# A change to a kernel

A Trainium2 kernel in Tile for eight cores. Each change is traced through the code before it is run; then its result is given, and at the end why.

## The inputs

From the reference program:

~~~python
kernel_name = 'mk_conv_seq_d1_conv_nchw512_be1c3b'
_drawn_inputs = setup_float32
def setup_float32(seed: int = 0):
    np.random.seed(seed)
    _w = jnp.asarray
    def _rec_inputs():
        import jax
        import jax.numpy as jnp
        _gk = jax.random.key(0)
        x = 7.22e-05 + 1 * jax.random.normal(jax.random.fold_in(_gk, 1), (16, 512, 32, 32), jnp.float32)
        return x
    x = _rec_inputs()
    def _L0_conv_setup():
        import jax, jax.numpy as jnp
        import numpy as np
        EPS_W = 0.0001
        EPS_PIX = 1e-08
        B_CONTRIB = 0.3
        def normalize_weight(w, eps=EPS_W):
            O = w.shape[0]
            fan_in = w.size // O
            wf = w.reshape(O, fan_in)
            n = jnp.linalg.norm(wf, axis=1, keepdims=True)
            alpha = np.float32(np.sqrt(1.0 / fan_in, dtype=np.float32))
            return (wf / (eps + alpha * n)).reshape(w.shape)
        def pixnorm(x, eps=EPS_PIX):
            return x / jnp.sqrt(jnp.mean(x * x, axis=-1, keepdims=True) + eps)
        key = jax.random.key(0)
        k1, k2, k3 = jax.random.split(key, 3)
        B, C, H, W = (16, 512, 32, 32)
        x = jax.random.normal(k1, (B, C, H, W), dtype=jnp.float32)
        w_proj = jax.random.normal(k2, (3 * C, C, 1, 1), dtype=jnp.float32)
        w_out = jax.random.normal(k3, (C, C, 1, 1), dtype=jnp.float32)
        return {'x': x, 'w_proj': w_proj, 'w_out': w_out}
    _L0_conv_all = _L0_conv_setup()
    _L0_conv_in = {k: v for k, v in _L0_conv_all.items() if k in ('w_proj', 'w_out', )}
    del _L0_conv_all
    return {
        "x": x,
        "L0_conv_w_proj": _L0_conv_in["w_proj"],
        "L0_conv_w_out": _L0_conv_in["w_out"],
    }
def setup_float32(seed=0):
    import zlib
    import numpy as np
    out = dict(_drawn_inputs(seed))
    spreads = {}
    factors = {}
    for name, (base, spread) in spreads.items():
        noise = np.random.default_rng([zlib.crc32(name.encode()), seed]).standard_normal(out[name].shape)
        drawn = base * np.exp(spread * noise) if base else spread * noise
        out[name] = jnp.asarray(drawn.astype(out[name].dtype))
    for name, factor in factors.items():
        out[name] = (out[name] * factor).astype(out[name].dtype)
    return out
def setup_inputs():
    return {k: jnp.asarray(v).astype(jnp.bfloat16) for k, v in setup_float32(0).items()}
~~~

## The kernel

This version passes the check below.

~~~python
import heapq
import math
from collections import deque
from concourse import mybir, bass
from concourse.libnrt import PhysicalAddress, get_dma_mask_from_physical, logical_to_physical_core_id
from concourse.masks import make_identity
BF = mybir.dt.bfloat16
F32 = mybir.dt.float32
ACT = mybir.ActivationFunctionType
ALU = mybir.AluOpType
ET = mybir.EngineType
AX = mybir.AxisListType
NB, CT, NP, NQ, N = 2, 4, 4, 4, 1024
WIN, NST, NMM = 2, 2, 4
HOR, SLACK, BAL, YU = 9.0, 1600.0, 5000.0, 2.2
ORDER = [(0, p, q) for p in range(2) for q in range(NQ)]
ORDER += [(0, p, q) for p in range(2, NP) for q in range(2)]
ORDER += [(0, 2, 2), (0, 2, 3), (1, 0, 0), (0, 3, 2), (1, 1, 0), (0, 3, 3), (1, 0, 1), (1, 2, 0), (1, 3, 0)]
ORDER += [(1, p, 1) for p in range(1, NP)] + [(1, p, q) for q in range(2, NQ) for p in range(NP)]
EPS_W, EPS_PIX, B_C = 1e-4, 1e-8, 0.3
A_C = 1.0 - B_C
DIV = math.sqrt(A_C * A_C + B_C * B_C)
def input_shard_spec():
    return {"x": (("core_a", "core_b", "hbm"), None, None, None)}
def kernel(tc, ins, outs):
    nc = tc.nc
    x, wp, wo, out = ins["x"], ins["L0_conv_w_proj"], ins["L0_conv_w_out"], outs[0]
    PE, V, S, G = nc.tensor, nc.vector, nc.scalar, nc.gpsimd
    xv = x[:, :, :, :].rearrange("b (t p) h w -> b p t (h w)", p=128)
    ov = out[:, :, :, :].rearrange("b (t p) h w -> b t p (h w)", p=128)
    ovr = out[:, :, :, :].rearrange("(r b) c h w -> b r c (h w)", b=NB)
    wpv = wp[:, :, :, :].rearrange("(p e t d) c u v -> e d p t (c u v)", p=NP, e=2, t=3, d=64)
    wov = wo[:, :, :, :].rearrange("(t p) c u v -> p t (c u v)", p=128)
    events = [(0, 0, 4, 0, 512), (0, 0, 4, 512, 512), (1, 0, 4, 0, 256), (1, 0, 4, 256, 256), (1, 0, 4, 512, 256),
              (1, 0, 2, 768, 256), (1, 2, 2, 768, 256)]
    from contextlib import ExitStack
    with ExitStack() as es:
        pool = lambda name, bufs, **k: es.enter_context(tc.tile_pool(name=name, bufs=bufs, **k))
        cp = pool("const", 1)
        dp = pool("dram", 1, space=bass.MemoryType.DRAM)
        wk = pool("work", 3)
        qkp = pool("qk", 6)
        ppool = pool("probs", 5)
        ps_s = pool("ps_s", NST, space=bass.MemoryType.PSUM)
        ps_m = pool("ps_m", NMM, space=bass.MemoryType.PSUM)
        land = [dp.tile([7, nt, 128, nf], BF, name=f"land{i}") for i, (b, t0, nt, f0, nf) in enumerate(events)]
        ys = [cp.tile([128, nt, nf], BF, name=f"y{i}") for i, (b, t0, nt, f0, nf) in enumerate(events)]
        cc = es.enter_context(tc.collective(
            replica_groups=[list(range(8))], shared_outs=[l[:] for l in land], sems=len(events)))
        es.enter_context(tc.manual_schedule(engines={ET.PE, ET.Pool, ET.DVE, ET.Activation}))
        wr = cp.tile([128, NP, 3, 512], BF, name="wr")
        wor = cp.tile([128, CT, 512], BF, name="wor")
        xs = [cp.tile([128, CT, N], BF, name=f"x{b}") for b in range(NB)]
        for e, q in ((0, nc.sync), (1, nc.scalar)):
            q.dma_start(out=wr[e * 64:e * 64 + 64, 0], in_=wpv[e][:, 0])
        for f, q in ((0, nc.sync), (512, nc.scalar)):
            q.dma_start(out=xs[0][:, :, f:f + 512], in_=xv[0][:, :, f:f + 512])
        for p in range(1, NP):
            for e in range(2):
                nc.sync.dma_start(out=wr[e * 64:e * 64 + 64, p], in_=wpv[e][:, p])
        nc.sync.dma_start(out=wor[:], in_=wov)
        nc.sync.dma_start(out=xs[1][:], in_=xv[1])
        ident = cp.tile([128, 128], BF, name="ident")
        make_identity(nc, ident[:])
        epsc = cp.tile([128, 1], F32, name="epsc")
        G.memset(epsc[:], EPS_PIX)
        S.preload_act_table_set("natural_log_exp_and_others")
        warm = cp.tile([128, 512], BF, name="warm")
        V.memset(warm[:], 0.0)
        pw = ps_s.tile([128, 2, 2, 256], F32, name="st")
        for i in range(10):
            PE.matmul(pw[:, i % 2].rearrange("p a b -> p (a b)"), warm[:, 0:128], warm[:], start=True, stop=True)
        ev, seq = [], [0]
        free, ready = dict(ACT=0.0, DVE=0.0, POOL=0.0), dict(ACT=[], DVE=[], POOL=[])
        done, mm, nm = {}, [0.0] * NMM, [0]
        def push(t, chain):
            if chain:
                seq[0] += 1
                heapq.heappush(ev, (t, seq[0], chain))
        def drain_events(t):
            while True:
                best = (ev[0][0], "") if ev else (1e30, "")
                for eng, q in ready.items():
                    while q and q[0][3][0] is None:
                        heapq.heappop(q)
                    if q:
                        best = min(best, (max(free[eng], q[0][4]), eng)) if len(q) == 1 else \
                            min(best, (max(free[eng], min(z[4] for z in q)), eng))
                if best[0] > t:
                    return
                if best[1] == "":
                    t0, _, chain = heapq.heappop(ev)
                    opts, mark = chain[0][:2]
                    if isinstance(opts, (int, float)):
                        push(t0 + opts, chain[1:])
                        continue
                    prio = chain[0][2] if len(chain[0]) > 2 else 1
                    box = [chain]
                    for o in opts:
                        seq[0] += 1
                        heapq.heappush(ready[o[0]], (prio, seq[0], o, box, t0))
                    continue
                now, eng = best
                prio, _, (_, dur, emit), box, t0 = heapq.heappop(ready[eng])
                chain, box[0] = box[0], None
                e = free[eng] = max(now, t0) + dur
                emit()
                if chain[0][1] is not None:
                    chain[0][1](e)
                push(e + 60, chain[1:])
        def dn(*name):
            return lambda e: done.__setitem__(name, e + 100)
        def fr(*name):
            k = nm[0] % NMM
            nm[0] += 1
            mm[k] = 1e17
            def mark(e):
                mm[k] = e + 60
                if name:
                    done[name] = e + 100
            return mark
        wnorm = cp.tile([128, 16], F32, name="wnorm")
        wscale = cp.tile([128, 16], F32, name="wscale")
        wT = [cp.tile([128, CT, 384], BF, name=f"wT{p}") for p in range(NP)]
        woT = [cp.tile([128, CT, 128], BF, name=f"woT{c}") for c in range(CT)]
        def w_prep(srcs, col, mul, names, t0):
            n, left, ws_ = len(srcs), [len(srcs)], wscale[:, col:col + len(srcs)]
            def square(i, act):
                sq = wk.tile([128, 512], BF, name="wsq")
                acc = wnorm[:, col + i:col + i + 1]
                if act:
                    S.activation(sq[:], srcs[i], ACT.Square, accum_out=acc)
                else:
                    V.scalar_tensor_tensor(out=sq[:], in0=srcs[i], scalar=1.0, in1=srcs[i], op0=ALU.mult, op1=ALU.mult,
                                           accum_out=acc)
            def root():
                S.activation(ws_, wnorm[:, col:col + n], ACT.Ln)
                S.activation(ws_, ws_, ACT.Exp, scale=0.5)
            def inv():
                V.tensor_scalar(ws_, ws_, EPS_W * math.sqrt(512.0), 1.0 / mul, op0=ALU.add, op1=ALU.mult)
                V.reciprocal(ws_, ws_)
            def scale(i):
                scaled[names[i]] = wk.tile([128, 512], BF, name="ws", bufs=6)
                V.tensor_scalar(scaled[names[i]][:], srcs[i], wscale[:, col + i:col + i + 1], None, op0=ALU.mult)
            def last(e):
                left[0] -= 1
                if not left[0]:
                    push(e + 60, [([("ACT", 200, root)], None), ([("DVE", 200, inv)], None)] +
                         [([("DVE", 260, lambda i=i: scale(i))], dn("s", *names[i])) for i in range(n)])
            for i in range(n):
                push(t0, [([("ACT", 620, lambda i=i: square(i, True)), ("DVE", 600, lambda i=i: square(i, False))], last)])
        scaled = {}
        def w_transpose(name, dst):
            pt = ps_m.tile([128, CT, 128], BF, name="pt", tag="mm")
            for c in range(CT):
                PE.transpose(pt[:, c, :], scaled[name][:, c * 128:c * 128 + 128], ident[:])
            return [([("DVE", 331, lambda: V.tensor_copy(dst, pt[:])), ("ACT", 500, lambda: S.copy(dst, pt[:]))], fr(*name), 0)]
        qkv = {}
        def qkv_proj(b, p, t):
            if t == 0:
                d = dict(
                    raw=wk.tile([128, 8, 384], BF, name="raw"), ve=qkp.tile([128, 8, 2, 65], BF, name="ve"),
                    qkT=qkp.tile([128, 2, N], BF, name="qkT"), ms=wk.tile([128, 8, 6], F32, name="ms"),
                    r=wk.tile([128, 8, 6], BF, name="r"), qkn=wk.tile([128, 8, 256], BF, name="qkn"))
                qkv[b, p] = d
                G.memset(d["ve"][:, :, :, 64:65], 1.0)
            d = qkv[b, p]
            raw, ms, r = d["raw"], d["ms"], d["r"]
            pm = ps_m.tile([128, 384], F32, name="pm", tag="mm")
            for c in range(CT):
                PE.matmul(pm[:], xs[b][:, c, t * 128:t * 128 + 128], wT[p][:, c, :], start=c == 0, stop=c == CT - 1)
            chain = [([("DVE", 465, lambda: V.tensor_copy(raw[:, t, :], pm[:])),
                       ("ACT", 500, lambda: S.copy(raw[:, t, :], pm[:]))], fr(), 0)]
            if t % 2:
                two = raw[:, t - 1:t + 1, :]
                sq = [None]
                def square(act):
                    sq[0] = wk.tile([128, 2, 384], BF, name="sq")
                    if act:
                        S.activation(sq[0][:], two, ACT.Square)
                    else:
                        G.tensor_tensor(sq[0][:], two, two, op=ALU.mult)
                chain.append(([("ACT", 750, lambda: square(True)), ("POOL", 1600, lambda: square(False))], None))
                chain.append(([("DVE", 865, lambda: V.tensor_reduce(
                    ms[:, t - 1:t + 1, :], sq[0][:].rearrange("p t (s d) -> p t s d", d=64), axis=AX.X, op=ALU.add))],
                    dn("R", b, p, t)))
            if t % 4 == 3:
                hs = slice(t - 3, t + 1)
                rw = raw[:, hs, :].rearrange("p t (s d) -> p t s d", d=64)
                def root():
                    ln = wk.tile([128, 4, 6], F32, name="ln")
                    S.activation(ln[:], ms[:, hs, :], ACT.Ln, bias=epsc[:, 0:1], scale=1.0 / 64)
                    S.activation(r[:, hs, :], ln[:], ACT.Exp, scale=-0.5)
                def qk_(eng):
                    eng.tensor_tensor(d["qkn"][:, hs, :].rearrange("p t (s d) -> p t s d", d=64), rw[:, :, 0:4, :],
                                      r[:, hs, 0:4].unsqueeze(3).to_broadcast([128, 4, 4, 64]), op=ALU.mult)
                def v_():
                    G.tensor_tensor(d["ve"][:, hs, :, 0:64], rw[:, :, 4:6, :],
                                    r[:, hs, 4:6].unsqueeze(3).to_broadcast([128, 4, 2, 64]), op=ALU.mult)
                chain.append(([("ACT", 400, root)], None))
                chain.append(([("POOL", 1900, lambda: qk_(G)), ("DVE", 1140, lambda: qk_(V))], dn("A", b, p, t)))
                chain.append(([("POOL", 1000, v_)], dn("V", b, p, t // 4)))
            return chain
        def qkv_transpose(b, p, h):
            d = qkv[b, p]
            pt = ps_m.tile([128, 2, 512], BF, name="pt", tag="mm")
            for s_ in range(2):
                for i in range(4):
                    PE.transpose(pt[:, s_, i * 128:i * 128 + 128], d["qkn"][:, h * 4 + i, s_ * 128:s_ * 128 + 128], ident[:])
            return [([("DVE", 600, lambda: V.tensor_copy(d["qkT"][:, :, h * 512:h * 512 + 512], pt[:])),
                  ("ACT", 960, lambda: S.copy(d["qkT"][:, :, h * 512:h * 512 + 512], pt[:]))], fr("T", b, p, h), 0)]
        probs = {}
        def scores(u, jj):
            b, p, q = u
            if jj == 0:
                probs[u] = ppool.tile([128, 4, 2, 2, 256], BF, name="P")
            qkT = qkv[b, p]["qkT"]
            st = ps_s.tile([128, 2, 2, 256], F32, name="st")
            for k in range(2):
                j = 2 * jj + k
                for e in range(2):
                    sl = slice(e * 64, e * 64 + 64)
                    PE.matmul(st[:, e, k, :], qkT[sl, 1, j * 128:j * 128 + 128], qkT[sl, 0, q * 256:q * 256 + 256],
                              start=True, stop=True)
            return st
        def exps(u, jj, st):
            S.activation(probs[u][:, jj], st[:], ACT.Exp, scale=0.125)
        oall = {}
        oT = [cp.tile([128, NQ, NP, 256], BF, name=f"oT{b}") for b in range(NB)]
        po_ = {}
        def av(u, j0=0, j1=8):
            b, p, q = u
            P, ve = probs[u], qkv[b, p]["ve"]
            if j0 == 0:
                po_[u] = ps_m.tile([128, 2, 2, 65], F32, name="po", tag="mm"), fr("AV", u)
            po, mark = po_[u]
            for e in range(2):
                for i in range(2):
                    for j in range(j0, j1):
                        PE.matmul(po[:, i, e, :], P[:, j // 2, e, j % 2, i * 128:i * 128 + 128], ve[:, j, e, :],
                                  start=(j == 0 if j1 - j0 == 8 else j == e == i == 0),
                                  stop=(j == 7 if j1 - j0 == 8 else j == 7 and e == i == 1))
            if j1 < 8:
                return []
            def norm():
                oall[u] = wk.tile([128, 2, 2, 64], BF, name="oall", bufs=5)
                rl = wk.tile([128, 2, 2], F32, name="rl")
                V.reciprocal(rl[:], po[:, :, :, 64])
                V.tensor_tensor(oall[u][:], po[:, :, :, 0:64], rl[:].unsqueeze(3).to_broadcast([128, 2, 2, 64]), op=ALU.mult)
            return [([("DVE", 450, norm)], mark, 0)]
        def o_transpose(us):
            pt = ps_m.tile([128, len(us), 256], BF, name="pt", tag="mm")
            for k, u in enumerate(us):
                for i in range(2):
                    PE.transpose(pt[:, k, i * 128:i * 128 + 128], oall[u][:, i].rearrange("p e d -> p (e d)"), ident[:])
            b, p, q = us[0]
            if len(us) == 1:
                dst, src = oT[b][:, q, p, :], pt[:, 0, :]
            elif us[1][2] == q:
                dst, src = oT[b][:, q, p:p + 2, :], pt[:]
            else:
                dst, src = oT[b][:, q:q + 2, p, :], pt[:]
            m = fr()
            def mark(e):
                m(e)
                for u in us:
                    done["OT", u] = e + 100
            return [([("DVE", 70 + 131 * len(us), lambda: V.tensor_copy(dst, src)),
                      ("ACT", 130 + 215 * len(us), lambda: S.copy(dst, src))], mark, 0)]
        pm_ = {}
        def out_proj(b, q, ch, p0=0, p1=NP):
            if p0 == 0:
                pm_[b, q, ch] = ps_m.tile([128, 2, 256], F32, name="pm", tag="mm"), fr("Y", b, q, ch)
            pm, mark = pm_[b, q, ch]
            for c in range(2):
                for p in range(p0, p1):
                    PE.matmul(pm[:, c, :], woT[2 * ch + c][:, p, :], oT[b][:, q, p, :], start=p == 0 and (p1 - p0 == NP or c == 0),
                              stop=p == NP - 1 and (p1 - p0 == NP or c == 1))
            if p1 < NP:
                return []
            for n, (eb, t0, nt, f0, nf) in enumerate(events):
                if eb == b and t0 <= 2 * ch < t0 + nt and f0 <= q * 256 < f0 + nf:
                    break
            dst = ys[n][:, 2 * ch - t0:2 * ch - t0 + 2, q * 256 - f0:q * 256 - f0 + 256]
            def res():
                V.scalar_tensor_tensor(out=dst, in0=xs[b][:, 2 * ch:2 * ch + 2, q * 256:q * 256 + 256], scalar=A_C / DIV,
                                       in1=pm[:], op0=ALU.mult, op1=ALU.add)
            chain = [([("DVE", 598, res)], mark, 0)]
            if 2 * ch + 2 == t0 + nt and q * 256 + 256 == f0 + nf:
                m0 = mark
                chain[0] = (chain[0][0], lambda e: (m0(e), print("EVENT", n, e, flush=True)), 0)
                if n < len(events) - 2:
                    chain.append(([("POOL", 500, lambda: send(n))], None))
                    chain.append((10000 if n < 2 else 6000, None))
                    chain.append(([("POOL", 500, lambda: receive(n))], None))
                elif n == len(events) - 1:
                    chain.append(([("POOL", 500, last_pieces)], None))
            return chain
        first = [True]
        def store_own(n, q):
            b, t0, nt, f0, nf = events[n]
            q.dma_start(out=ov[b, t0:t0 + nt, :, f0:f0 + nf].rearrange("t p f -> p t f"), in_=ys[n][:])
        def store_others(n, q, arm):
            b, t0, nt, f0, nf = events[n]
            ld, sem = land[n], cc.sems[n]
            tot = 0
            for rr in range(1, 8):
                ph = logical_to_physical_core_id(arm.logical + rr, 0)
                tot += get_dma_mask_from_physical(ph, arm.pa.phys).bit_count()
            cc.wait_inc(sem, tot, acquire=[ld[:]])
            q.dma_start(out=ovr[b, 1:8, t0 * 128:(t0 + nt) * 128, f0:f0 + nf], in_=ld.rearrange("r t p f -> r (t p) f"))
        def remote(n, arm):
            r = arm.logical % 8
            pa = PhysicalAddress.from_phys(logical_to_physical_core_id(arm.logical - r, 0))
            mask = get_dma_mask_from_physical(arm.pa.phys, pa.phys)
            cc.remote_dma(land[n][r - 1].rearrange("t p f -> p t f"), ys[n][:], remote_sem=cc.sems[n],
                          pid=pa.pnc, routing_id=pa.rid, dma_engine_mask=mask)
        def send(n):
            for arm in tc.SwitchCoreId([ET.Pool, ET.SP], n=128):
                if arm.logical % 8 == 0:
                    if first[0]:
                        cc.wait_entry_barrier(synchronizes=[land[n][:]])
                    store_own(n, nc.sync)
                else:
                    remote(n, arm)
            first[0] = False
        def receive(n):
            for arm in tc.SwitchCoreId([ET.Pool, ET.SP], n=128):
                if arm.logical % 8 == 0:
                    store_others(n, nc.sync, arm)
        def last_pieces():
            n = len(events) - 2
            for arm in tc.SwitchCoreId([ET.Pool, ET.SP, ET.Activation], n=128):
                if arm.logical % 8 == 0:
                    store_own(n, nc.sync)
                    store_own(n + 1, nc.scalar)
                    store_others(n, nc.sync, arm)
                    store_others(n + 1, nc.scalar, arm)
                else:
                    remote(n, arm)
                    remote(n + 1, arm)
        units = ORDER
        pos = {u: n for n, u in enumerate(units)}
        first_use = {}
        for n, (b, p, q) in enumerate(units):
            first_use.setdefault((b, p), n)
        work = []
        def add(urg, cost, needs, name, emit):
            work.append((urg, len(work), cost, needs, name, emit))
        for (b, p), n in first_use.items():
            if b == 0:
                for t in range(3):
                    add(n - 8.0, 264, [("s", "w", p, t)], ("w", p, t),
                        lambda p=p, t=t: w_transpose(("w", p, t), wT[p][:, :, t * 128:t * 128 + 128]))
            for t in range(8):
                add(n - 6 + 0.4 * t - 9 * (n == 0), 790, [("w", p, t) for t in range(3)], ("A", b, p, t),
                    lambda b=b, p=p, t=t: qkv_proj(b, p, t))
            for h in range(2):
                add(n - 2.5 - 9 * (n == 0), 528, [("A", b, p, 4 * h + 3)], ("T", b, p, h), lambda b=b, p=p, h=h: qkv_transpose(b, p, h))
        for c in range(CT):
            add(13, 264, [("s", "wo", c)], ("wo", c), lambda c=c: w_transpose(("wo", c), woT[c][:]))
        end = units[-1]
        for n, u in enumerate(units):
            b, p, q = u
            need = [("V", b, p, 0), ("V", b, p, 1)]
            if u == end:
                add(n + 1.5, 792, [("P3", u)] + need, ("AVA", u), lambda u=u: av(u, 0, 6))
                add(n + 1.6, 264, [("P", u)], ("AVB", u), lambda u=u: av(u, 6, 8))
            else:
                add(n + 1.6, 1056, [("P", u)] + need, ("AV", u), lambda u=u: av(u))
        pairs = [[(0, p, q), (0, p, q + 1)] for p in range(NP) for q in (0, 2)]
        pairs += [[(1, p, q), (1, p + 1, q)] for q in range(NQ) for p in (0, 2)]
        pairs[-1:] = [[u] for u in pairs[-1]]
        for us in pairs:
            add(max(pos[u] for u in us) + 2.6, 132 * len(us), [("AV", u) for u in us], ("OT", us), lambda us=us: o_transpose(us))
        for b in range(NB):
            for q in range(NQ):
                last = max(pos[b, p, q] for p in range(NP))
                for ch in range(2):
                    w = [("wo", c) for c in range(2 * ch, 2 * ch + 2)]
                    f = lambda *a, b=b, q=q, ch=ch: out_proj(b, q, ch, *a)
                    if (b, q) == (1, NQ - 1):
                        add(last + 1.55, 788, [("OT", (b, p, q)) for p in range(NP - 1)] + w, ("YA", b, q, ch), lambda f=f: f(0, NP - 1))
                        add(last + 3.2, 263, [("OT", (b, NP - 1, q))], ("YB", b, q, ch), lambda f=f: f(NP - 1, NP))
                    else:
                        add(last + YU, 1050, [("OT", (b, p, q)) for p in range(NP)] + w, ("Y", b, q, ch), f)
        work.sort(key=lambda w: w[:2])
        st_free, ns, backlog, act_end = [0.0] * NST, 0, [0], [0.0]
        tiles = deque((u, jj) for u in units for jj in range(4))
        for p, t0 in enumerate((3500.0, 7000.0, 22000.0, 40000.0)):
            w_prep([wr[:, p, t_, :] for t_ in range(3)], 3 * p, 1.0, [("w", p, t_) for t_ in range(3)], t0)
        w_prep([wor[:, c, :] for c in range(CT)], 12, B_C / DIV, [("wo", c) for c in range(CT)], 55000.0)
        t = 5000.0
        while work or tiles:
            drain_events(t)
            cur = pos[tiles[0][0]] if tiles else 99
            def start(need):
                return max([done.get(z, 1e18) for z in need], default=0.0)
            def pick(t, cur):
                for i, w in enumerate(work):
                    if w[0] > cur + HOR:
                        break
                    if start(w[3]) <= t and (w[4][0] in ("AVB", "YB") or mm[nm[0] % NMM] <= t):
                        return i
                return None
            if tiles:
                n, tl = 0, list(tiles)[:WIN]
                for i, (u, jj) in enumerate(tl):
                    b, p, q = u
                    need = [("T", b, p, 0), ("T", b, p, 1)]
                    if jj == 0 and pos[u] >= 5:
                        need.append(("AV", units[pos[u] - 5]))
                    if start(need) <= t and st_free[(ns + i) % NST] <= t + 108:
                        n += 1
                    else:
                        break
                hungry = max(act_end[0] - t, 0) + 904 * backlog[0] < SLACK
                rem = sum(w[2] for w in work) + (263 + 108) * len(tiles)
                want = min(len(tl), WIN if rem > 904 * len(tiles) + BAL else 1)
                if n >= want and (hungry or pick(t, cur) is None):
                    t += 108
                    for i in range(n):
                        u, jj = tiles.popleft()
                        print("MODEL", 4, t, "S", u, jj, flush=True)
                        st = scores(u, jj)
                        t += 263
                        backlog[0] += 1
                        def mark(e, u=u, jj=jj, k=ns % NST):
                            st_free[k] = e + 100
                            backlog[0] -= 1
                            act_end[0] = e
                            if jj >= 2:
                                done["P3" if jj == 2 else "P", u] = e + 150
                        st_free[ns % NST] = 1e17
                        ns += 1
                        push(t + 150, [([("ACT", 904, lambda u=u, jj=jj, st=st: exps(u, jj, st))], mark, 0)])
                    t += 108
                    continue
            best = pick(t, cur)
            if best is None:
                t += 25
                if t > 1e6:
                    raise RuntimeError(f"no work can start: {[w[4] for w in work[:8]]} {tiles}")
                continue
            urg, _, cost, needs, name, emit = work.pop(best)
            print("MODEL", dict(w=4, wo=4, A=4, T=8, AV=32, AVA=24, AVB=8, OT=2 * (len(name[1]) if name[0] == "OT" else 0), Y=8, YA=6, YB=2)[name[0]], t, name, flush=True)
            t += cost
            push(t + 60, emit())
        drain_events(1e9)
~~~

## The check

Each version is built for the chip and then run in the instruction-level simulator with its race detector on. The run must end, and the outputs must be finite and agree with the reference within bounds. A version can fail by a data race, a semaphore race, a deadlock, NaN or inf, wrong values, a read of memory that it has not written, or a refusal by the build. The simulator fills memory that was never written with NaN and refuses most reads of bytes that still belong to an earlier tile. Tile gives a tile its slot at its first write; tiles of one tag take their slots in the order in which the code first writes them, while other ready work may be reordered; a deadlock over slots is found when the kernel is built.

## Change 1, to the kernel above

~~~diff
--- before.py
+++ after.py
@@ -18,6 +18,7 @@
 ORDER += [(0, 2, 2), (0, 2, 3), (1, 0, 0), (0, 3, 2), (1, 1, 0), (0, 3, 3), (1, 0, 1), (1, 2, 0), (1, 3, 0)]
 ORDER += [(1, p, 1) for p in range(1, NP)] + [(1, p, q) for q in range(2, NQ) for p in range(NP)]
 EPS_W, EPS_PIX, B_C = 1e-4, 1e-8, 0.3
+SAFE = 160.0
 A_C = 1.0 - B_C
 DIV = math.sqrt(A_C * A_C + B_C * B_C)
 def input_shard_spec():
@@ -39,8 +40,8 @@
         cp = pool("const", 1)
         dp = pool("dram", 1, space=bass.MemoryType.DRAM)
         wk = pool("work", 3)
-        qkp = pool("qk", 6)
-        ppool = pool("probs", 5)
+        qkp = pool("qk", 8)
+        ppool = pool("probs", 4)
         ps_s = pool("ps_s", NST, space=bass.MemoryType.PSUM)
         ps_m = pool("ps_m", NMM, space=bass.MemoryType.PSUM)
         land = [dp.tile([7, nt, 128, nf], BF, name=f"land{i}") for i, (b, t0, nt, f0, nf) in enumerate(events)]
@@ -126,7 +127,7 @@
         def w_prep(srcs, col, mul, names, t0):
             n, left, ws_ = len(srcs), [len(srcs)], wscale[:, col:col + len(srcs)]
             def square(i, act):
-                sq = wk.tile([128, 512], BF, name="wsq")
+                sq = wk.tile([128, 512], BF, name="wsq", bufs=1)
                 acc = wnorm[:, col + i:col + i + 1]
                 if act:
                     S.activation(sq[:], srcs[i], ACT.Square, accum_out=acc)
@@ -140,7 +141,7 @@
                 V.tensor_scalar(ws_, ws_, EPS_W * math.sqrt(512.0), 1.0 / mul, op0=ALU.add, op1=ALU.mult)
                 V.reciprocal(ws_, ws_)
             def scale(i):
-                scaled[names[i]] = wk.tile([128, 512], BF, name="ws", bufs=6)
+                scaled[names[i]] = wk.tile([128, 512], BF, name="ws", bufs=4)
                 V.tensor_scalar(scaled[names[i]][:], srcs[i], wscale[:, col + i:col + i + 1], None, op0=ALU.mult)
             def last(e):
                 left[0] -= 1
@@ -155,13 +156,67 @@
             for c in range(CT):
                 PE.transpose(pt[:, c, :], scaled[name][:, c * 128:c * 128 + 128], ident[:])
             return [([("DVE", 331, lambda: V.tensor_copy(dst, pt[:])), ("ACT", 500, lambda: S.copy(dst, pt[:]))], fr(*name), 0)]
+        safe = [cp.tile([128, 32], BF, name=f"safe{b}") for b in range(NB)]
+        for b in range(NB):
+            G.memset(safe[b][:], 1.0)
+        ones = cp.tile([128, 1], BF, name="ones")
+        G.memset(ones[:], 1.0)
+        bad = [cp.tile([1, 1], mybir.dt.int32, name=f"bad{b}") for b in range(NB)]
+        bad_reg = {}
+        def flag(b):
+            pf = ps_m.tile([1, 32], F32, name="pf", tag="mm")
+            PE.matmul(pf[:], ones[:], safe[b][:], start=True, stop=True)
+            def low():
+                lo = wk.tile([1, 1], F32, name="lo")
+                V.tensor_reduce(lo[:], pf[:], axis=AX.X, op=ALU.min)
+                V.tensor_scalar(bad[b][:], lo[:], 127.5, None, op0=ALU.is_lt)
+            return [([("DVE", 200, low)], fr("F", b), 0)]
+        def load_flag(b):
+            bad_reg[b] = nc.values_load(bad[b][0:1, 0:1], engines=[ET.PE, ET.Activation, ET.DVE])
+            done["FL", b] = 0.0
+            return []
+        def guard(us, name):
+            done[name] = 0.0
+            with tc.If(bad_reg[us[0][0]] > 0):
+                st = ps_s.tile([128, 2, 512], F32, name="st")
+                for u in us:
+                    attention_with_max(u, st)
+            return []
+        def attention_with_max(u, st):
+            b, p, q = u
+            qkT, ve = qkv[b, p]["qkT"], qkv[b, p]["ve"]
+            for i0 in (q * 256, q * 256 + 128):
+                of = wk.tile([128, 128], BF, name="of", bufs=1)
+                for e in range(2):
+                    sl = slice(e * 64, e * 64 + 64)
+                    for k in range(2):
+                        PE.matmul(st[:, k, :], qkT[sl, 0, i0:i0 + 128], qkT[sl, 1, k * 512:k * 512 + 512], start=True, stop=True)
+                    mx = wk.tile([128, 4], F32, name="mx", bufs=1)
+                    V.tensor_reduce(mx[:, 0:1], st[:].rearrange("p a b -> p (a b)"), axis=AX.X, op=ALU.max)
+                    V.tensor_scalar(mx[:, 1:2], mx[:, 0:1], -0.125, None, op0=ALU.mult)
+                    pr = wk.tile([128, 1024], BF, name="pr", bufs=1)
+                    S.activation(pr[:], st[:].rearrange("p a b -> p (a b)"), ACT.Exp, bias=mx[:, 1:2], scale=0.125,
+                                 accum_out=mx[:, 2:3])
+                    prT = wk.tile([128, 2, 512], BF, name="prT", bufs=1)
+                    for k in range(2):
+                        for j in range(4):
+                            PE.matmul(st[:, k, j * 128:j * 128 + 128], pr[:, k * 512 + j * 128:k * 512 + j * 128 + 128], ident[:],
+                                      start=True, stop=True)
+                        V.tensor_copy(prT[:, k, :], st[:, k, :])
+                    for j in range(8):
+                        PE.matmul(st[:, 0, 0:64], prT[:, j // 4, j % 4 * 128:j % 4 * 128 + 128], ve[:, j, e, 0:64],
+                                  start=j == 0, stop=j == 7)
+                    V.reciprocal(mx[:, 3:4], mx[:, 2:3])
+                    V.tensor_scalar(of[:, e * 64:e * 64 + 64], st[:, 0, 0:64], mx[:, 3:4], None, op0=ALU.mult)
+                PE.matmul(st[:, 1, 0:128], of[:], ident[:], start=True, stop=True)
+                V.tensor_copy(oT[b][:, q, p, i0 - q * 256:i0 - q * 256 + 128], st[:, 1, 0:128])
         qkv = {}
         def qkv_proj(b, p, t):
             if t == 0:
                 d = dict(
                     raw=wk.tile([128, 8, 384], BF, name="raw"), ve=qkp.tile([128, 8, 2, 65], BF, name="ve"),
                     qkT=qkp.tile([128, 2, N], BF, name="qkT"), ms=wk.tile([128, 8, 6], F32, name="ms"),
-                    r=wk.tile([128, 8, 6], BF, name="r"), qkn=wk.tile([128, 8, 256], BF, name="qkn"))
+                    r=wk.tile([128, 8, 6], BF, name="r"), qkn=wk.tile([128, 8, 256], BF, name="qkn", bufs=2))
                 qkv[b, p] = d
                 G.memset(d["ve"][:, :, :, 64:65], 1.0)
             d = qkv[b, p]
@@ -191,13 +246,20 @@
                     ln = wk.tile([128, 4, 6], F32, name="ln")
                     S.activation(ln[:], ms[:, hs, :], ACT.Ln, bias=epsc[:, 0:1], scale=1.0 / 64)
                     S.activation(r[:, hs, :], ln[:], ACT.Exp, scale=-0.5)
+                def check():
+                    c1 = wk.tile([128, 8, 4], F32, name="c1")
+                    c2 = wk.tile([128, 8, 4], BF, name="c2")
+                    G.tensor_tensor(c1[:], ms[:, :, 0:4], r[:, :, 0:4], op=ALU.mult)
+                    G.tensor_tensor(c1[:], c1[:], r[:, :, 0:4], op=ALU.mult)
+                    G.tensor_scalar(c2[:], c1[:], SAFE, None, op0=ALU.is_le)
+                    G.tensor_tensor(safe[b][:], safe[b][:], c2[:].rearrange("p t s -> p (t s)"), op=ALU.mult)
                 def qk_(eng):
                     eng.tensor_tensor(d["qkn"][:, hs, :].rearrange("p t (s d) -> p t s d", d=64), rw[:, :, 0:4, :],
                                       r[:, hs, 0:4].unsqueeze(3).to_broadcast([128, 4, 4, 64]), op=ALU.mult)
                 def v_():
                     G.tensor_tensor(d["ve"][:, hs, :, 0:64], rw[:, :, 4:6, :],
                                     r[:, hs, 4:6].unsqueeze(3).to_broadcast([128, 4, 2, 64]), op=ALU.mult)
-                chain.append(([("ACT", 400, root)], None))
+                chain.append(([("ACT", 400, root)], None if t < 7 else lambda e: push(e + 60, [([("POOL", 500, check)], dn("C", b, p))])))
                 chain.append(([("POOL", 1900, lambda: qk_(G)), ("DVE", 1140, lambda: qk_(V))], dn("A", b, p, t)))
                 chain.append(([("POOL", 1000, v_)], dn("V", b, p, t // 4)))
             return chain
@@ -373,6 +435,20 @@
         pairs[-1:] = [[u] for u in pairs[-1]]
         for us in pairs:
             add(max(pos[u] for u in us) + 2.6, 132 * len(us), [("AV", u) for u in us], ("OT", us), lambda us=us: o_transpose(us))
+        groups = [[(0, p, q) for p in range(NP) for q in (h, h + 1)] for h in (0, 2)]
+        groups += [[(1, p, q) for p in range(NP)] for q in range(NQ)]
+        groups[-1:] = [groups[-1][:-1], groups[-1][-1:]]
+        for b in range(NB):
+            first_y = min(max(pos[u] for u in g) for g in groups if g[0][0] == b)
+            add(first_y - 1, 60, [("C", b, p) for p in range(NP)], ("F", b), lambda b=b: flag(b))
+            add(first_y - 0.5, 100, [("F", b)], ("FL", b), lambda b=b: load_flag(b))
+        gate = {}
+        for n, g in enumerate(groups):
+            last = max(pos[u] for u in g)
+            for u in g:
+                gate[u] = ("G", n)
+            add(last + (1.5 if n == len(groups) - 2 else YU - 0.1), 100, [("OT", u) for u in g] + [("FL", g[0][0])], ("G", n),
+                lambda g=g, n=n: guard(g, ("G", n)))
         for b in range(NB):
             for q in range(NQ):
                 last = max(pos[b, p, q] for p in range(NP))
@@ -380,10 +456,10 @@
                     w = [("wo", c) for c in range(2 * ch, 2 * ch + 2)]
                     f = lambda *a, b=b, q=q, ch=ch: out_proj(b, q, ch, *a)
                     if (b, q) == (1, NQ - 1):
-                        add(last + 1.55, 788, [("OT", (b, p, q)) for p in range(NP - 1)] + w, ("YA", b, q, ch), lambda f=f: f(0, NP - 1))
-                        add(last + 3.2, 263, [("OT", (b, NP - 1, q))], ("YB", b, q, ch), lambda f=f: f(NP - 1, NP))
+                        add(last + 1.55, 788, [gate[b, 0, q]] + w, ("YA", b, q, ch), lambda f=f: f(0, NP - 1))
+                        add(last + 3.2, 263, [gate[b, NP - 1, q]], ("YB", b, q, ch), lambda f=f: f(NP - 1, NP))
                     else:
-                        add(last + YU, 1050, [("OT", (b, p, q)) for p in range(NP)] + w, ("Y", b, q, ch), f)
+                        add(last + YU, 1050, [gate[b, 0, q]] + w, ("Y", b, q, ch), f)
         work.sort(key=lambda w: w[:2])
         st_free, ns, backlog, act_end = [0.0] * NST, 0, [0], [0.0]
         tiles = deque((u, jj) for u in units for jj in range(4))
@@ -400,7 +476,7 @@
                 for i, w in enumerate(work):
                     if w[0] > cur + HOR:
                         break
-                    if start(w[3]) <= t and (w[4][0] in ("AVB", "YB") or mm[nm[0] % NMM] <= t):
+                    if start(w[3]) <= t and (w[4][0] != "G" or st_free[ns % NST] <= t) and (w[4][0] in ("AVB", "YB", "FL", "G") or mm[nm[0] % NMM] <= t):
                         return i
                 return None
             if tiles:
@@ -408,8 +484,8 @@
                 for i, (u, jj) in enumerate(tl):
                     b, p, q = u
                     need = [("T", b, p, 0), ("T", b, p, 1)]
-                    if jj == 0 and pos[u] >= 5:
-                        need.append(("AV", units[pos[u] - 5]))
+                    if jj == 0 and pos[u] >= 4:
+                        need.append(("AV", units[pos[u] - 4]))
                     if start(need) <= t and st_free[(ns + i) % NST] <= t + 108:
                         n += 1
                     else:
@@ -443,7 +519,9 @@
                     raise RuntimeError(f"no work can start: {[w[4] for w in work[:8]]} {tiles}")
                 continue
             urg, _, cost, needs, name, emit = work.pop(best)
-            print("MODEL", dict(w=4, wo=4, A=4, T=8, AV=32, AVA=24, AVB=8, OT=2 * (len(name[1]) if name[0] == "OT" else 0), Y=8, YA=6, YB=2)[name[0]], t, name, flush=True)
+            print("MODEL", dict(w=4, wo=4, A=4, T=8, AV=32, AVA=24, AVB=8, F=1, FL=0, G=0, OT=2 * (len(name[1]) if name[0] == "OT" else 0), Y=8, YA=6, YB=2)[name[0]], t, name, flush=True)
             t += cost
+            if name[0] == "G":
+                ns += 1
             push(t + 60, emit())
         drain_events(1e9)
~~~

### Trace

1. The diff, hunk by hunk.
 - `SAFE = 160.0` is added.
 - Pools: `qk` goes 6 to 8, `probs` 5 to 4; tag `wsq` drops to 1, `ws` to 4, `qkn` to 2.
 - New const tiles `safe`, `ones`, `bad`; new `flag` (tag `mm`, tile `pf`), `load_flag` (registers on PE, ACT, DVE), `guard` (a `tc.If` with an `st` tile) and `attention_with_max` (tags `of`, `mx`, `pr`, `prT`).
 - `check` on Pool, pushed after the second `root` of each head pair (tags `c1`, `c2`).
 - Scheduling: `groups`, `gate`, work items F, FL, G; the Y needs move from OT to the gate; the probs need becomes `pos[u] - 4`; `pick` gets a condition for G; a G advances `ns`.

2. SBUF space, in bytes per partition.
 - Const: `ys` 16384, `wr` 12288, `wor` 4096, `xs` 16384, `ident` 256, `epsc` 32, `warm` 1024, norms 128, `wT` 12288, `woT` 4096, `oT` 16384; new `safe` 128, `ones` 32, `bad` 64. Sum 83584.
 - Work: `wsq` 1024, `ws` 4096, `raw` 18432, `ms` 576, `r` 288, `qkn` 8192, `sq` 4608, `ln` 288, `oall` 2560, `rl` 96, `lo` 96, `c1` 384, `c2` 192, `of` 256, `mx` 32, `pr` 2048, `prT` 2048. Sum 45216.
 - `qk`: (2080 + 4096) × 8 = 49408. `probs`: 8192 × 4 = 32768.
 - Total 210976. The Trainium skill's SBUF page gives about 208 KiB usable, about 212,800; about 1,800 remain. The same sum for the version before is 209728. It fits, narrowly.

3. PSUM. `ps_s` has 2 slots of 4096 bytes (two banks each), `ps_m` 4 slots of one bank: 8 banks. The guard's `st` `[128, 2, 512]` F32 is 4096 bytes under the same tag, and `pf` is 128 bytes in an `mm` slot. Nothing grows.

4. Does `qk` at 8 keep `qkT` and `ve` alive for the guard? There are 2 × 4 = 8 pairs `(b, p)`, so each has its own slot and none is recycled. A late read in `attention_with_max` finds its own data.

5. `probs` at 4: the write for position n needs `("AV", units[pos[u] - 4])` done, and that mark is set by the `norm` event, after `av` has issued its matmuls. Position 4 waits for AV of position 0; the last, 31, for position 27. No write waits on an untraced reader. The split AVA/AVB names belong only to `end`, never looked up this way.

6. `ws` at 4: first writes go p0 to slots 0, 1, 2; p1 to 3, 0, 1; p2 to 2, 3, 0; p3 to 1, 2, 3; `wo` to 0, 1, 2, 3. Could a DVE scale wait on a transpose not yet issued, whose PSUM copy sits behind it on DVE? p1 starts at 7000 and scales near 9000, while p0's transposes (urgency -8) are ready near 5500. p2 scales near 24000, after p1's transposes at urgency -4. p3 scales near 42000 and `wo` near 57000; p2 and p3 are first used at positions 8 and 10, at about 3.6 µs a unit. By these estimates the readers are already traced.

7. `qkn` at 2: the first write for a pair must follow the transposes of the pair two back. First uses are 0, 4, 8, 10, 14, 16, 19, 20. The t = 3 projection has urgency n - 4.8 and T has n - 2.5: (0,3) 5.2 against T(0,1) 1.5; (1,1) 11.2 against T(0,3) 7.5; (1,2) 14.2 against T(1,0) 11.5; (1,3) 15.2 against T(1,1) 13.5. The older T always sorts first. `pick` can pass over a T whose "A" is not done, so this is a margin in model time rather than a rule; four projections of 790 lie between. `wsq` at 1 has its only access in the writing instruction, so it merely serializes.

8. Is everything `check` reads written? It is pushed by the mark of the t = 7 `root`, which follows the t = 7 reduction. The t = 3 root belongs to another chain started about 3160 ns of model time earlier, at the same ACT priority and an earlier sequence number. `c1 = ms * r * r` is about 64, below 160. All operands are SBUF, so Pool is allowed; each core reads partitions it wrote itself, or data that ACT or DVE wrote behind Tile's semaphores. `safe` is memset to 1 before any multiply.

9. The flag: `PE.matmul(pf[:], ones[:], safe[b][:])` has K = 128, M = 1, N = 32 and gives 128 in each column. `safe` has 8 × 4 = 32 columns, matching `c2`. F waits for all four C marks. DVE takes the minimum and writes `lo < 127.5` as int32 0. FL needs F, whose mark follows emission of `low`; hence `bad[b]` is written before the register load is traced.

10. Does an untaken branch damage anything? `bad_reg` is on PE, ACT and DVE, exactly the engines of the body. The guard is issued only when `st_free[ns % NST] <= t`, so the `exps` reading the slot's previous tile is traced. `ns += 1` after it advances the model's rotation; the entry stays at or below t, as the guard leaves nothing queued. Tile supplies the waits around the block; the printed lines give no cross-branch semaphore of their own.

11. The body if it were taken: `st` is written by matmuls within one bank each; `pr` and `prT` are written before they are read; `mx[:, 2:3]` comes from the activation and `mx[:, 3:4]` from the reciprocal. Dependencies are between tiles in trace order. DVE instructions have one PSUM input each.

12. Gates: for b = 0, groups {q 0, 1} and {q 2, 3} cover every p, and Y looks up `gate[0, 0, q]`. For b = 1 there is one group per q, the last split into p 0–2 and p 3; YA uses `gate[1, 0, 3]`, YB `gate[1, 3, 3]`. So each `oT` piece read has its OT need inside the gate. F's urgency comes before FL's, and FL is a need of G; no circular need. F's `fr` advances `nm` once, with one `mm` tile. G and FL take no `mm` slot, and `pick` exempts them.

13. Weighing: no fault is certain. The riskiest new access is the guard's `st` inside the conditional, closed by the `st_free` test. Remaining risks are about 1,800 bytes of space, the narrower `qkn` ring, and the conditional under the manual schedule. The forecast is a pass, with the flag 0 and results unchanged.

Verdict before the run: it passes the check (chance of passing: 72 in 100).

### Result

The version passed the check.

## Why change 1 passed

A near version deadlocked:

~~~text
concourse.bass_interp.DeadlockException: Deadlock detected!
Tile pt_1887 (needed by I-1877, BassTileConditionalBlock from kernel.py::180) is waiting for a slot of tag 'mm' of pool 'ps_m' (bufs=4); only 1 of that tag's slots is held (by pm_1870), but this control-flow block can't start until as many are free as its body uses.
If the tiles on a line above must be live at the same time, raise bufs= for their tag or give some of them another tag.
Core 0, ins I-2902, InstTensorCopy from kernel.py::227 deadlocked waiting for instruction I-1877, BassTileConditionalBlock from kernel.py::180 to start in instruction I-2902
[cut]
~~~

From that version to this one:

~~~diff
--- before.py
+++ after.py
@@ -179,8 +179,9 @@
             done[name] = 0.0
             with tc.If(bad_reg[us[0][0]] > 0):
+                st = ps_s.tile([128, 2, 512], F32, name="st")
                 for u in us:
-                    attention_with_max(u)
+                    attention_with_max(u, st)
             return []
-        def attention_with_max(u):
+        def attention_with_max(u, st):
             b, p, q = u
             qkT, ve = qkv[b, p]["qkT"], qkv[b, p]["ve"]
@@ -189,5 +190,4 @@
                 for e in range(2):
                     sl = slice(e * 64, e * 64 + 64)
-                    st = ps_s.tile([128, 2, 512], F32, name="st")
                     for k in range(2):
                         PE.matmul(st[:, k, :], qkT[sl, 0, i0:i0 + 128], qkT[sl, 1, k * 512:k * 512 + 512], start=True, stop=True)
@@ -198,17 +198,17 @@
                     S.activation(pr[:], st[:].rearrange("p a b -> p (a b)"), ACT.Exp, bias=mx[:, 1:2], scale=0.125,
                                  accum_out=mx[:, 2:3])
-                    pt = ps_m.tile([128, 8, 128], BF, name="pt", tag="mm")
+                    prT = wk.tile([128, 2, 512], BF, name="prT", bufs=1)
+                    for k in range(2):
+                        for j in range(4):
+                            PE.matmul(st[:, k, j * 128:j * 128 + 128], pr[:, k * 512 + j * 128:k * 512 + j * 128 + 128], ident[:],
+                                      start=True, stop=True)
+                        V.tensor_copy(prT[:, k, :], st[:, k, :])
                     for j in range(8):
-                        PE.transpose(pt[:, j, :], pr[:, j * 128:j * 128 + 128], ident[:])
-                    prT = wk.tile([128, 8, 128], BF, name="prT", bufs=1)
-                    V.tensor_copy(prT[:], pt[:])
-                    po = ps_m.tile([128, 64], F32, name="po", tag="mm")
-                    for j in range(8):
-                        PE.matmul(po[:], prT[:, j, :], ve[:, j, e, 0:64], start=j == 0, stop=j == 7)
+                        PE.matmul(st[:, 0, 0:64], prT[:, j // 4, j % 4 * 128:j % 4 * 128 + 128], ve[:, j, e, 0:64],
+                                  start=j == 0, stop=j == 7)
                     V.reciprocal(mx[:, 3:4], mx[:, 2:3])
-                    V.tensor_scalar(of[:, e * 64:e * 64 + 64], po[:], mx[:, 3:4], None, op0=ALU.mult)
-                pt = ps_m.tile([128, 128], BF, name="pt", tag="mm")
-                PE.transpose(pt[:], of[:], ident[:])
-                V.tensor_copy(oT[b][:, q, p, i0 - q * 256:i0 - q * 256 + 128], pt[:])
+                    V.tensor_scalar(of[:, e * 64:e * 64 + 64], st[:, 0, 0:64], mx[:, 3:4], None, op0=ALU.mult)
+                PE.matmul(st[:, 1, 0:128], of[:], ident[:], start=True, stop=True)
+                V.tensor_copy(oT[b][:, q, p, i0 - q * 256:i0 - q * 256 + 128], st[:, 1, 0:128])
         qkv = {}
         def qkv_proj(b, p, t):
@@ -477,5 +477,5 @@
                     if w[0] > cur + HOR:
                         break
-                    if start(w[3]) <= t and (w[4][0] in ("AVB", "YB", "FL", "G") or mm[nm[0] % NMM] <= t):
+                    if start(w[3]) <= t and (w[4][0] != "G" or st_free[ns % NST] <= t) and (w[4][0] in ("AVB", "YB", "FL", "G") or mm[nm[0] % NMM] <= t):
                         return i
                 return None
@@ -522,4 +522,6 @@
             print("MODEL", dict(w=4, wo=4, A=4, T=8, AV=32, AVA=24, AVB=8, F=1, FL=0, G=0, OT=2 * (len(name[1]) if name[0] == "OT" else 0), Y=8, YA=6, YB=2)[name[0]], t, name, flush=True)
             t += cost
+            if name[0] == "G":
+                ns += 1
             push(t + 60, emit())
         drain_events(1e9)
~~~

The easiest break was slot reservation by the conditional. The message gives the rule: a control-flow block "can't start until as many are free as its body uses".

In the near version the body allocated `pt`, `po` and a second `pt` under tag `mm`. That is 10 allocations per unit on 4 slots, so it likely wanted all 4. `pm_1870` held one. Its reader is likely I-2902, an `InstTensorCopy` that matches `V.tensor_copy(raw[:, t, :], pm[:])` in `qkv_proj`. The message has I-2902 waiting for block I-1877 to start, so the block waited for the slot and the copy waited for the block. `pick` exempts "G" from the `mm` test, so nothing made sure that `mm` was drained first.

Here the body takes no `mm` slot. Scores, transposes by `ident[:]`, and the AV product all go through one `st = ps_s.tile([128, 2, 512], F32, name="st")`, allocated once per guard. The block therefore needs one of the two `st` slots. `w[4][0] != "G" or st_free[ns % NST] <= t` lets a guard start only after the `exps` of that slot's previous tile has been emitted, and `ns += 1` advances the model's rotation. The tags `of`, `mx`, `pr` and `prT` belong to the body alone, so no outside tile holds them.

On a chip. No chip run of this version is shown, and a pass in the simulator leaves that open.

The trace in hindsight. The forecast was right. Step 10 decided it, through the `st_free` test, with the `mm`-free body noted in step 12. Neither states the message's rule that a block needs its slots free at its start, so the near version's danger on `mm` was not weighed as a risk.

Step 11 is false in "DVE instructions have one PSUM input each": the reciprocal and the -0.125 scaling read only `mx`, so the true count is at most one.

Steps 6 and 7 rested on estimated model times. The pass settles that the 210976-byte total was accepted, that the `ws` and `qkn` rings did not deadlock, and that the conditional works under the manual schedule in this build. Values from the taken branch are not run if, as step 13 forecasts, the flag stays 0.

To carry over. When, under a manual schedule, a conditional body allocates tiles from a ring shared with outside work, count the slots it needs free at its start, and check that the last readers of enough holders to free that many are emitted before the block.
